# A change to a kernel

A Trainium2 kernel in raw Bass. Each change is traced through the code before it is run; then its result is given, and at the end why.

## The inputs

From the reference program:

~~~python
kernel_name = 'mk_conv_seq_d4_conv_nhwc256_r2_772e75'
~~~

The reference program's inputs, by name, type and shape:

~~~text
x: float32 [2, 32, 32, 128]
L0_conv_qkv_w: float32 [128, 384]
L0_conv_qkv_b: float32 [384]
L0_conv_rpb: float32 [8, 13, 13]
L0_conv_proj_w: float32 [128, 128]
L0_conv_proj_b: float32 [128]
L0_conv_g1_w: float32 [128, 32]
L0_conv_g1_b: float32 [32]
L0_conv_g2_w: float32 [32, 1]
L0_conv_g2_b: float32 [1]
L0_conv_ln_g: float32 [128]
L0_conv_ln_b: float32 [128]
L1_conv_kernel: float32 [3, 3, 128]
L2_conv_Wq: float32 [128, 128]
L2_conv_bq: float32 [128]
L2_conv_Wk: float32 [128, 128]
L2_conv_bk: float32 [128]
L2_conv_Wv: float32 [128, 128]
L2_conv_bv: float32 [128]
L2_conv_gamma: float32 [1]
L3_conv_afno_w1: float32 [2, 16, 8, 64]
L3_conv_afno_b1: float32 [2, 16, 64]
L3_conv_afno_w2: float32 [2, 16, 64, 8]
L3_conv_afno_b2: float32 [2, 16, 8]
L3_conv_wq: float32 [128, 128]
L3_conv_bq: float32 [128]
L3_conv_wk: float32 [128, 128]
L3_conv_bk: float32 [128]
L3_conv_wv: float32 [128, 128]
L3_conv_bv: float32 [128]
L3_conv_lnk_g: float32 [8, 16]
L3_conv_lnk_b: float32 [8, 16]
L3_conv_lnv_g: float32 [8, 16]
L3_conv_lnv_b: float32 [8, 16]
L3_conv_wo: float32 [128, 128]
L3_conv_bo: float32 [128]
L3_conv_w_up: float32 [1024, 128]
L3_conv_b_up: float32 [1024]
L3_conv_w_down: float32 [128, 1024]
L3_conv_b_down: float32 [128]
L3_conv_n1_g: float32 [128]
L3_conv_n1_b: float32 [128]
L3_conv_n2_g: float32 [128]
L3_conv_n2_b: float32 [128]
L3_conv_n3_g: float32 [128]
L3_conv_n3_b: float32 [128]
~~~

## The kernel

This version passes the check below. Parts that the changes do not touch are left out, as marked.

~~~python
from contextlib import ExitStack
import numpy as np
import concourse.bass as bass
from concourse import mybir
F32 = mybir.dt.float32
BF16 = mybir.dt.bfloat16
F32R = mybir.dt.float32r
ALU = mybir.AluOpType
ACT = mybir.ActivationFunctionType
AXIS = mybir.AxisListType
C = 128
IMG, H, W = 2, 32, 32
TOK = H * W
T = IMG * TOK
TILE = 512
NT = T // TILE
NH, HD = 8, 16
HG = 4
NG = NH // HG
NB = IMG * NG
K = 7
# ... lines 22 to 25 left out
QR, QC = 8, 16
# ... lines 27 to 40 left out
HALF = C // 2
# ... lines 42 to 52 left out
def table_at(rb, half):
    at = 0
# ... lines 55 to 62 left out
def shape_constants():
# ... lines 64 to 68 left out
    den = np.zeros((C, C))
# ... lines 70 to 80 left out
    pad = K // 2
    mult = np.ones(H)
# ... lines 83 to 102 left out
    d0 = np.zeros((H, 4, 2, 3, H))
# ... lines 104 to 108 left out
    dg = np.zeros((H, 4, 2, 2, H))
# ... lines 110 to 113 left out
    e0 = np.zeros((2, 2, IMG, H, IMG, 2, H))
    eg = np.zeros((2, 2, IMG, H, IMG, 4, H))
# ... lines 116 to 125 left out
def place_constants():
    at, parts, n = {}, [], 0
    for name, a in shape_constants().items():
        at[name] = (n, a.shape[1])
        parts.append(a.astype(np.float32))
        n += a.shape[1]
    return at, np.ascontiguousarray(np.concatenate(parts, axis=1))
CAT, CONSTS = place_constants()
VEC = ["bq0_0", "bq0_1", "bk0_0", "bk0_1", "pb0", "lng0", "lnb0", "g1b", "g2b"] + [f"kc{i}" for i in range(9)] + \
      [f"b{a}2_{p}" for a in "qk" for p in range(2)] + ["bn2_0", "bn2_1", "ls_q", "ls_k"] + [f"lb{a}_{p}" for a in "qk" for p in range(2)] + ["bv2", "gamma", "n1g", "n1b", "n2g", "n2b", "n3g", "n3b", "bq3", "bk3", "bv3", "bo3", "bdn",
       "lvg", "lvb"] + [f"bup{i}" for i in range(FF)] + [f"ab1_{i}" for i in range(16)] + ["ab2_0", "ab2_1", "bv0"]
VAT = {n: i for i, n in enumerate(VEC)}
W0 = [("wq", 2 * C), ("wk", 2 * C), ("wv", C), ("pw", C), ("pwg0", C), ("pwg1", C), ("g1w", C // 4), ("g2w", C)]
W0E = 5 * C
W2 = [("wq2", 2 * C), ("wk2", 2 * C), ("wn2", 2 * C), ("wv2", C)]
VI = NCH * VB + HD
# ... lines 142 to 173 stand in the diff
    at, n = {}, 0
    for name, w in ws:
        at[name] = (n, w)
        n += w
    return at, n
def build(nc, io):
# ... lines 180 to 183 left out
    with ctx:
# ... lines 185 to 188 left out
        def rounded(name, region, column, shape):
            return nc.alloc_sbuf_tensor_at(name, shape, F32R, offset=start[region] + 4 * column)
        sems = {}
        def sem(name):
            if name not in sems:
                sems[name] = ctx.enter_context(nc.semaphore(name))
            return sems[name]
        ps = ctx.enter_context(nc.psum_tensor("ps", [128, 8, TILE], F32))
# ... lines 197 to 199 left out
        w2 = sb("w2", [C, W2N])
# ... lines 201 to 204 left out
        xt = sb("xt", [C, T])
        pad = sb("pad", [C, IMG, H + 2, W + 2])
        x2 = sb("x2", [C, T])
        r_v = sb("r_v", [C, 4096])
        kd = r_v[:, 2736:2736 + 9 * C].rearrange("p (i n) -> p i n", n=C)
        mx = sb("mx", [C, 64])
        mm16 = sb("mm16", [C, 16])
        r_tab = sb("r_tab", [C, TABN])
        zmaxr = rounded("zmaxr", "r_tab", W3N + 2048, [C, 1024])
        zmax = zmaxr[:, :].bitcast(F32)
        r_stk = sb("r_stk", [C, 12288])
        r_prt = sb("r_prt", [C, 4096])
# ... lines 217 to 221 left out
        def vv(name, n=1):
            return vec[:, VAT[name]:VAT[name] + n]
        def ww(t, at, name):
            o, n = at[name]
            return t[:, o:o + n]
        ident, cen, avg, dens = cc("ident"), cc("cen"), cc("avg"), cc("den")
# ... lines 228 to 231 left out
        vreg = (r_v, r_prt)
# ... lines 233 to 240 left out
        def value_dims(region, first, blocks, rows):
            return region[0:rows, VB * first:VB * (first + blocks)].rearrange("p (n d) -> p n d", d=VS)[:, :, 0:HD]
        def sums_at(region, blocks):
            return region[:, 0:VB * blocks].rearrange("p (n d) -> p n d", d=VS)[:, :, HD]
        stkr = rounded("stkr", "r_stk", 0, [C, 12288])[:, :].rearrange("p (s a e n) -> p s a e n", s=3, a=2, e=2)
        stk3r = rounded("stk3r", "r_tab", 0, [C, 4096])[:, :].rearrange("p (a e n) -> p a e n", a=2, e=2)
        def stack(b):
            return stkr[:, b] if b < 3 else stk3r
        xb = r_prt[:, 0:1024]
        nhi, nlo = rounded("nhi", "r_prt", 1024, [C, 1024]), rounded("nlo", "r_prt", 2048, [C, 1024])
        lw = [rounded(f"lw{i}", "r_prt", 1024 * i, [C, 1024])[:, :].rearrange("p (b n) -> p b n", b=2) for i in range(2)]
        NK = 14 * KCOLS
        score = r_p[:, 0:8 * NK].rearrange("p (s h n) -> p s h n", s=2, h=HG)
        pt = r_p[:, 8 * NK:8 * NK + 6 * TILE].rearrange("p (s n) -> p s n", n=TILE)
        pa2 = r_p[:, :].rearrange("p (s n) -> p s n", s=12)
        oraw = r_o[:, :].rearrange("p (b n) -> p b n", b=NB)
        def piece(region, column):
            return region[:, column:column + TILE]
        def rec(layer, i):
            return piece(r_stk, 8192 + TILE * (i % 4) if i < 4 or layer == 3 else 4096 + TILE * (i - 4))
        def og(i):
            return oraw[:, 2 * (i // 4) + i % 2, tile(i // 2 % 2)]
# ... lines 263 to 265 left out
        ysum = x2[:, :].rearrange("p (t n) -> p t n", n=TILE)
        xwin = x2[:, 0:2 * H * KCOLS]
        g1s = x2[:, 2 * TILE:3 * TILE]
        gz = x2[:, 3 * TILE:4 * TILE]
# ... lines 270 to 279 left out
        tapped = r_tab[:, W3N:W3N + 2048]
# ... lines 281 to 287 left out
        tmp = r_prt[:, 0:2048].rearrange("p (t n) -> p t n", n=TILE)
# ... lines 289 to 303 left out
        csh = r_prt[:, 2 * FT:4 * FT].rearrange("p (b n) -> p b n", b=2)
        cw = r_prt[:, 0:256]
        cwb = r_prt[:, 256:512]
        cbs = r_prt[:, 512:768]
        kvt = r_prt[:, 768:768 + 2 * C].rearrange("p (i n) -> p i n", i=IMG)
        kws = r_prt[:, 1024:1024 + 2 * C].rearrange("p (i n) -> p i n", i=IMG)
        ms = r_prt[:, 1280:1280 + 2 * C].rearrange("p (i n) -> p i n", i=IMG)
        kvx = r_prt[:, 1536:1536 + 6 * C].rearrange("p (i n) -> p i n", n=C)
        rsk = r_prt[:, 2304:2560]
        kc = r_p[:, 0:32 * (C + 1)].rearrange("p (t a n) -> p t a n", a=2, n=C + 1)
        kcm = r_p[:, 0:32 * (C + 1)].rearrange("p (m n) -> p m n", n=C + 1)
        ksum = r_prt[:, 2560:2560 + 2 * C].rearrange("p (i n) -> p i n", i=IMG)
# ... lines 316 to 318 left out
        whi, wlo = rounded("whi", "r_v", 0, [C, 2048]), rounded("wlo", "r_v", 2048, [C, 2048])
        x7hi, x7lo = rounded("x7hi", "r_o", 2048, [C, T]), rounded("x7lo", "r_prt", 0, [C, T])
        hidhi, hidlo = (rounded(n, "r_stk", HRING * TILE * i, [C, HRING, TILE]) for i, n in enumerate(("hidhi", "hidlo")))
# ... lines 322 to 325 left out
        def tile(t):
            return slice(t * TILE, (t + 1) * TILE)
# ... lines 328 to 331 left out
        def up_bias(half, e):
            t, p = up_item(e)
            return vv(f"ab1_{8 * half + 4 * t + p}")
        def mm(out, lhsT, rhs, start=True, stop=True, **kw):
            return nc.tensor.matmul(out, lhsT, rhs, start=start, stop=stop, **kw)
        nblk, fa, acn = [0], [0], [0]
        for u in range(NU):
            nb = len(BLOCKS[unit(u)[1]])
            nblk.append(nblk[-1] + nb)
            fa.append(fa[-1] + nb - 1)
            if u % 4 == 3:
# ... lines 343 to 351 stand in the diff
        @block.sync
        def _(sp):
            sp.dma_start(w0[:, 0:W0E], io["w0"][:, 0:W0E]).then_inc(sem("in_w0"), 16)
            sp.dma_start(xt[:, tile(0)], io["xT"][:, tile(0)]).then_inc(sem("in_x0"), 16)
            sp.dma_start(vec[:, :], io["vec"]).then_inc(sem("in_vec"), 16)
            sp.dma_start(xt[:, tile(1)], io["xT"][:, tile(1)]).then_inc(sem("in_x1"), 16)
            def load_table(rb, half, first, heads):
                o, n = table_at(rb, half)
                cols = slice(o + first * n, o + (first + heads) * n)
                sp.dma_start(r_tab[:, cols], io["tab"][:, cols]).then_inc(sem(f"in_tab{rb}{half}{first // HG}"), 16)
# ... lines 362 to 372 left out
            sp.dma_start(w2[:, :], io["w2"]).then_inc(sem("in_w2"), 16)
            for b in range(1, NB):
                sp.wait_ge(sem("nlo"), b)
                sp.wait_ge(sem("blank"), (4, 12, 8)[b - 1])
                for head in range(HG):
                    pr, e = head // 2, head % 2
                    for a in range(2):
                        rows = slice(64 * a + HD * head, 64 * a + HD * (head + 1))
                        for r in range(3):
                            src = (nlo if r == 2 - a else nhi)[rows, :].bitcast(F32)
                            dst = stack(b)[64 * e + HD * r:64 * e + HD * (r + 1), a, pr, :]
                            sp.dma_start(dst.bitcast(F32), src).then_inc(sem(f"stk2_{b}"), 16)
            sp.wait_ge(sem("exp2"), 2 * PERIODS)
            sp.dma_start(r_tab[:, 0:W3N], io["w3"]).then_inc(sem("in_w3"), 16)
            for t in range(NT):
                sp.wait_ge(sem("y_ready"), t + 1)
                sp.dma_start(io["out"][:, tile(t)], x2[:, tile(t)]).then_inc(sem("out"), 16)
# ... lines 390 to 401 stand in the diff
            def values_2(img, part, bank):
                for c in range(4 * part, 4 * part + 4):
                    o = TOK * img + 128 * c
                    last = mm(ps[:, bank + c // 4, 128 * (c % 4):128 * (c % 4) + 128], x2[:, o:o + 128], ww(w2, W2A, "wv2"))
# ... lines 406 to 410 left out
            def values0(img, j, bank):
                if j == 0:
                    pe.wait_ge(sem("xwin"), 2 * img + 2)
                for i in range(4):
                    block_ = 4 * j + i
                    o = KCOLS * (H * (block_ // 10) + VROWS[block_ % 10])
                    last = mm(ps[0:6 * KCOLS, bank, C * i:C * (i + 1)], xwin[:, o:o + 6 * KCOLS], ww(w0, W0A, "wv"))
                last.then_inc(sem("v0"), 1)
            def denominator(layer, i):
                mm(ps[:, den_bank(layer, i), :], dens, og(i) if layer == 3 else o4(i)).then_inc(sem("den"), 1)
            def heads2(t):
                img, qh = t // 2, t % 2
                pe.wait_ge(sem("og"), 4 * img + 4)
# ... lines 424 to 428 left out
                last.then_inc(sem("hb"), 1)
            def centre(k, t, src, ready):
                pe.wait_ge(sem(ready), t + 1)
                mm(ps[:, cen_bank(k, t), :], cen, src(t)).then_inc(sem("cen"), 1)
            def variance(k, t):
# ... lines 434 to 437 left out
            def norm(k, src, ready):
                for t in range(NT):
                    centre(k, t, src, ready)
# ... lines 441 to 443 left out
            pwg = ww(w0, W0A, "pwg0"), ww(w0, W0A, "pwg1")
            def l0_scores(u):
# ... lines 446 to 450 left out
                first = QC * (H * half + QR * rb)
# ... lines 452 to 470 left out
            def l0_values(u):
# ... lines 472 to 475 left out
                at = 256 * g + 128 * (u // 2 % 2)
# ... lines 477 to 486 left out
            def l0_job(s):
# ... lines 488 to 490 left out
                elif s == 4:
                    pe.wait_ge(sem("vev0"), 5)
                    pe.wait_ge(sem("in_w0b"), 16)
                    mm(ps[:, 7, 0:1], ww(w0, W0A, "pw"), vv("bv0")).then_inc(sem("pbe_mm"), 1)
# ... lines 495 to 518 left out
                elif s in DEN:
# ... lines 520 to 523 left out
                    elif i < 3:
                        pe.wait_ge(sem("sig"), i)
                    else:
                        pe.wait_ge(sem("yg"), 1)
                    denominator(3, i)
                elif s in BC:
                    t = BC[s]
                    if t < 2:
                        pe.wait_ge(sem("gl"), 1)
                        pe.wait_ge(sem("lnd"), t + 1)
# ... lines 534 to 539 left out
                elif s in HB:
                    t = HB[s]
                    pe.wait_ge(sem("og0"), 2 * t + 2)
                    pe.wait_ge(sem("lnd" if t == 0 else "sq"), 3 if t == 0 else 1)
# ... lines 544 to 546 left out
                    mm(ps[:, 7, :], pwg[1], og(2 * t + 1), start=False).then_inc(sem("hb"), 1)
                elif s in CEN:
                    t = CEN[s]
                    pe.wait_ge(sem("y0"), t + 1)
                    if t == 0:
                        pe.wait_ge(sem("lnd"), 4)
# ... lines 553 to 555 left out
                elif s in VAR:
                    t = VAR[s]
                    pe.wait_ge(sem("sq"), t + 1)
                    if t == 0:
                        pe.wait_ge(sem("yg"), 2)
                    else:
                        pe.wait_ge(sem("sig"), 3)
# ... lines 563 to 586 left out
                    l0_turn(s - 1, 2)
                if s + 1 < NU:
                    l0_scores(s + 1)
                l0_job(s)
            pe.wait_ge(sem("tt0"), HG * NU)
# ... lines 592 to 598 stand in the diff
                r0 = 16 * (t % 2) + i // 3
                return mm(ps[:, bank, :], kd[:, k, :], pad[:, t // 2, r0:r0 + 16, i % 3:i % 3 + W], start=k == 0, stop=k == conv_end)
            pe.wait_ge(sem("lnout"), 2)
            for t in range(2):
                for k in range(len(PE_TAPS)):
                    last = tap(t, k, t)
# ... lines 605 to 619 stand in the diff
                    pe.wait_ge(sem("cenb"), 4)
                elif kind == "variance":
                    pe.wait_ge(sem("lv"), 4)
                elif kind == "values":
                    pe.wait_ge(sem("vev2"), 2)
            def l2_first(r, bank):
                b, pr, qh = phase(r // 8)
                qt, kh = r // 2 % 4, r % 2
                if r % 8 == 0:
                    if b:
                        pe.wait_ge(sem(f"stk2_{b}"), 24 * 16)
                    else:
                        pe.wait_ge(sem("sp2"), 2 * pr + 2)
# ... lines 633 to 637 left out
            def l2_turn(m, bank):
                pe.wait_ge(sem("zmax"), m + 1)
                for qt in range(4):
                    o = TILE * (m % 2) + C * qt
                    last = nc.tensor.transpose(ps[:, bank, C * qt:C * (qt + 1)], zmax[:, o:o + C], ident)
                last.then_inc(sem("s1_2"), 1)
            def l2_entry(e):
                kind, i, k = order[e]
                bank = 2 * (slot[e] % 2)
                if slot[e] >= 0 and k == 0:
                    slot_free(slot[e])
                if kind == "first":
# ... lines 650 to 676 stand in the diff
                elif kind == "variance":
                    pe.wait_ge(sem("sq"), 4)
# ... lines 679 to 694 stand in the diff
                elif u > 2:
                    pe.wait_ge(sem("exp2"), u - 2)
                rows = slice(64 * e, 64 * e + PARTS + 2)
                mm(ps[:, l2_bank(u), :], stack(b)[rows, 1, pr, 128 * c:128 * c + 128],
                   stack(b)[rows, 0, pr, tile(qh)]).then_inc(sem("s2_2"), 1)
            def l2_values(j):
                m, c = j // 8, j % 8
                b, pr, qh = phase(m)
                if c == 0:
                    if m:
                        pe.wait_ge(sem("accev2"), m)
                    if m % 8 == 0:
                        pe.wait_ge(sem("vsc"), m // 8 + 1)
# ... lines 708 to 714 left out
            for q in range(PERIODS + AHEAD + 2):
                p = q - AHEAD
                if 0 <= p < PERIODS:
                    l2_second(2 * p)
                if q < PERIODS:
                    first = ends[q - 1] if q else 0
                    l2_entry(first)
                if 0 <= p < PERIODS:
# ... lines 723 to 730 stand in the diff
                denominator(4, i)
            for t in range(NT):
                heads2(t)
            norm(1, lambda t: xt[:, tile(t)], "x3_ready")
            for t in range(NT):
                pe.wait_ge(sem("lnout"), NT + t + 1)
# ... lines 737 to 752 left out
            for m in range(4):
# ... lines 754 to 758 left out
                for j in range(8):
                    for u in range(2):
                        first = (8 * img + j) * C + HALF * half + 32 * u
                        wgt = zt[:, first:first + 32]
# ... lines 763 to 836 left out
            pe.wait_ge(sem("lnout"), 2 * NT + NT)
# ... lines 838 to 849 left out
            pe.wait_ge(sem("kc"), 8)
# ... lines 851 to 857 left out
            for img in range(IMG):
# ... lines 859 to 862 left out
                mm(ps[:, 7, 256 + img:257 + img], kws[:, img, :], vv("bq3")).then_inc(sem("km"), 1)
# ... lines 864 to 897 left out
        def _(act):
            def normalise(layer, items):
                for i in range(items[0], items[-1] + 2):
                    if i <= items[-1]:
                        act.wait_ge(sem("den"), 2 * NT * (layer - 3) + i + 1)
                        nc.scalar.activation(rec(layer, i), ps[:, den_bank(layer, i), :], ACT.Ln).then_inc(sem("lnd"), 1)
                    if i > items[0]:
                        act.wait_ge(sem("lnd"), 2 * NT * (layer - 3) + i)
                        nc.scalar.activation(rec(layer, i - 1), rec(layer, i - 1), ACT.Exp, scale=-1.0).then_inc(sem("rec"), 1)
# ... lines 907 to 909 left out
            def deviation(k, t):
                act.wait_ge(sem("var"), NT * k + t + 1)
                nc.scalar.activation(rss(k, t), ps[:, var_bank(k, t), :], ACT.Ln, bias=eps).then_inc(sem("lv"), 1)
                act.wait_ge(sem("lv"), NT * k + t + 1)
                nc.scalar.activation(rss(k, t), rss(k, t), ACT.Exp, scale=-0.5).then_inc(sem("rs"), 1)
# ... lines 915 to 923 left out
            def keys0(img, n, bank):
                g, t = n // 4, n // 2 % 2
                act.wait_ge(sem("qk0"), 8 * img + n + 1)
                nc.scalar.activation(qk0[:, img, 1, g, tile(t)], ps[:, bank, :], ACT.Identity, bias=vv(f"bk0_{g}")).then_inc(sem("kev"), 1)
# ... lines 928 to 931 left out
            def weights0(u, h):
                n = KR[unit(u)[1]] * KCOLS
                act.wait_ge(sem("tt0"), HG * u + h + 1)
                nc.scalar.activation(score[:, u % 2, h, 0:n], score[:, u % 2, h, 0:n], ACT.Exp,
                                     bias=mx[:, HG * (u % 2) + h:HG * (u % 2) + h + 1], scale=-1.0).then_inc(sem("ex0"), 1)
# ... lines 937 to 954 left out
            def job0(j):
                if j < 4:
                    values0(0, j + 1, 7)
                elif j == 4:
                    act.wait_ge(sem("pbe_mm"), 1)
                    nc.scalar.activation(pbe, ps[:, 7, 0:1], ACT.Identity, bias=vv("pb0")).then_inc(sem("pbe_ready"), 1)
# ... lines 961 to 965 left out
                elif j == G1:
                    act.wait_ge(sem("g1"), 1)
                    nc.scalar.activation(g1s, ps[:, 7, :], ACT.Relu, bias=vv("g1b")).then_inc(sem("g1r"), 1)
                elif j == G2:
                    act.wait_ge(sem("gz"), 1)
                    nc.scalar.activation(gz, gz, ACT.Exp, scale=-1.0).then_inc(sem("ge"), 1)
                    act.wait_ge(sem("ge"), 1)
                    nc.scalar.activation(gz, gz, ACT.Ln, bias=ones[:, 0:1]).then_inc(sem("gl"), 1)
                elif j in DEN:
                    i = DEN[j]
                    act.wait_ge(sem("den"), i + 1)
                    nc.scalar.activation(rec(3, i), ps[:, 7, :], ACT.Ln).then_inc(sem("lnd"), 1)
                    act.wait_ge(sem("lnd"), i + 1)
                    nc.scalar.activation(rec(3, i), rec(3, i), ACT.Exp, scale=-1.0).then_inc(sem("rec"), 1)
                elif j in BC:
                    t = BC[j]
                    act.wait_ge(sem("gb"), t + 1)
                    nc.scalar.activation(gate[:, t, :], ps[:, 7, :], ACT.Exp, scale=-1.0).then_inc(sem("sig"), 1)
# ... lines 984 to 987 left out
                elif j in VAR:
                    t = VAR[j]
                    act.wait_ge(sem("var"), t + 1)
                    nc.scalar.activation(rss(0, t), ps[:, 7, :], ACT.Ln, bias=eps).then_inc(sem("lv"), 1)
                    act.wait_ge(sem("lv"), t + 1)
                    nc.scalar.activation(rss(0, t), rss(0, t), ACT.Exp, scale=-0.5).then_inc(sem("rs"), 1)
# ... lines 994 to 1018 left out
                if s < NU:
                    weights0(s, 3)
                if s % 4 == 1 and s > 4:
                    take0(s // 4 - 1)
# ... lines 1023 to 1045 stand in the diff
                    act.wait_ge(sem("np2"), 2 * i)
# ... lines 1047 to 1053 stand in the diff
                    nc.scalar.activation(sq1, t1b, ACT.Square).then_inc(sem("sq"), 2)
                elif kind == "variance" and k:
                    act.wait_ge(sem("var"), 4)
                    nc.scalar.activation(sq1.rearrange("p (b n) -> p b n", b=2), ps[:, bank:bank + 2, :], ACT.Ln, bias=eps).then_inc(sem("lv"), 2)
                    act.wait_ge(sem("lv"), 4)
                    nc.scalar.activation(sq1, sq1, ACT.Exp, scale=-0.5).then_inc(sem("rs"), 2)
                elif kind == "values" and k:
# ... lines 1061 to 1066 left out
            def weights2(u):
# ... lines 1068 to 1070 left out
                nc.scalar.activation(pa2[:, u % 12, :], ps[:, l2_bank(u), :], ACT.Exp).then_inc(sem("exp2"), 1)
# ... lines 1072 to 1074 left out
            for q in range(1, PERIODS + AHEAD):
# ... lines 1076 to 1080 left out
                if q <= PERIODS:
                    for e in range(ends[q - 2] if q > 1 else 0, ends[q - 1]):
# ... lines 1083 to 1085 left out
            take2(PH - 1)
            normalise(4, range(2 * NT))
            for t in range(NT):
                act.wait_ge(sem("hb"), NT + t + 1)
                nc.scalar.activation(tmp[:, t, :].rearrange("p (b n) -> p b n", b=2), ps[:, 2 * t:2 * t + 2, 0:256], ACT.Identity,
                                     bias=gb2, scale=vv("gamma")).then_inc(sem("gx"), 1)
# ... lines 1092 to 1108 left out
            def shrink_in(q):
# ... lines 1110 to 1113 left out
                nc.scalar.activation(tsh[:, q % 2, 0:n], ps[:, 6 + q % 2, 0:n], ACT.Identity, bias=vv(f"ab2_{half}")).then_inc(sem("tsh"), 1)
# ... lines 1115 to 1139 left out
            for j in range(8):
                act.wait_ge(sem("kc"), j + 1)
                nc.scalar.activation(ksq[:, 512 * j:512 * j + 512].rearrange("p (m n) -> p m n", n=C), kcm[:, 4 * j:4 * j + 4, 0:C], ACT.Square).then_inc(sem("ksq"), 1)
            for i in range(2):
                s = slice(128 * i, 128 * i + 128)
                act.wait_ge(sem("kvar"), 4 * (i + 1))
                nc.scalar.activation(rsk[:, s], rsk[:, s], ACT.Ln, bias=eps, scale=1.0 / DH_G).then_inc(sem("klv"), 1)
                act.wait_ge(sem("klv"), i + 1)
                nc.scalar.activation(rsk[:, s], rsk[:, s], ACT.Exp, scale=-0.5).then_inc(sem("krs"), 1)
            for img in range(IMG):
# ... lines 1150 to 1153 left out
                nc.scalar.activation(bvecs[:, img:img + 1], ps[:, 7, 256 + img:257 + img], ACT.Identity, bias=vv("bo3")).then_inc(sem("km_ev"), 1)
            norm(3)
            for cnt in range(FF * NT):
                act.wait_ge(sem("up"), cnt + 1)
                if cnt >= GRING:
                    act.wait_ge(sem("hidlo"), cnt - GRING + 1)
                nc.scalar.activation(hidraw[:, cnt % GRING, :], ps[:, cnt % 6, :], ACT.Gelu, bias=vv(f"bup{cnt % FF}")).then_inc(sem("gelu"), 1)
# ... lines 1161 to 1172 stand in the diff
                elif m == 0:
                    dve.wait_ge(sem("zero_max"), 1)
                v.tensor_scalar(zr[:, :, PARTS], w, -1.0, None, ALU.mult).then_inc(sem("zhi"), 1)
                dve.wait_ge(sem("zhi"), m + 1)
                v.scalar_tensor_tensor(zr[:, :, PARTS + 1], w, -1.0, z[:, :, PARTS], ALU.mult, ALU.subtract).then_inc(sem("zmax"), 1)
            def high2(j):
                pr, a, bank = j // 2, 1 - j % 2, PJ[j]
                dve.wait_ge(sem("low2"), j + 1)
                v.scalar_tensor_tensor(stkr[:, 0, a, pr, :].rearrange("p (b n) -> p b n", b=2), ps[:, bank:bank + 2, :], vv(f"b{'qk'[a]}2_{pr}"),
                                       lw[j % 2].bitcast(F32),
                                       ALU.add, ALU.subtract).then_inc(sem("sp2"), 1)
            def l2_entry(e):
                kind, i, k = order[e]
                bank = 2 * (slot[e] % 2)
# ... lines 1187 to 1201 stand in the diff
                    v.scalar_tensor_tensor(x2[:, TOK:T].rearrange("p (b n) -> p b n", b=2), ps[:, 4:6, :], pbe, gate[:, 2:4, :],
                                           ALU.add, ALU.mult).then_inc(sem("yg"), 2)
                elif kind == "centred":
                    dve.wait_ge(sem("cen"), 4)
                    bank = 2 * (slot[at["centre", 0, 0]] % 2)
                    v.tensor_copy(t1b.rearrange("p (b n) -> p b n", b=2), ps[:, bank:bank + 2, :]).then_inc(sem("cenb"), 2)
            def normalised(layer, items):
                for i in items:
                    dve.wait_ge(sem("rec"), 2 * NT * (layer - 3) + i + 1)
                    v.tensor_tensor(o4(i), o4(i), rec(layer, i), ALU.mult)\
                        .then_inc(sem("og"), 1)
            def norm(k, g, b, out, tiles=range(NT)):
                for t in tiles:
                    dve.wait_ge(sem("rs"), NT * k + t + 1)
                    centred = t1s(k, t) if k == 0 else ps[:, cen_bank(k, t), :]
                    v.scalar_tensor_tensor(t1s(k, t), centred, vv(g), rss(k, t), ALU.mult, ALU.mult).then_inc(sem("ng"), 1)
                    dve.wait_ge(sem("ng"), NT * k + t + 1)
                    dst, src = out(t), t1s(k, t)
                    if len(dst.shape) == 3:
                        src = src.rearrange("p (r c) -> p r c", c=W)
                    v.tensor_scalar(dst, src, vv(b), None, ALU.add).then_inc(sem("lnout"), 1)
            dve.wait_ge(sem("in_vec"), 16)
            v.tensor_scalar(gb2, vv("bv2"), vv("gamma"), None, ALU.mult).then_inc(sem("gb2"), 1)
            def taps():
                dve.wait_ge(sem("lnout"), 2)
                dst = x2[:, 0:TOK].rearrange("p (r c) -> p r c", c=W)
                for j, i in enumerate(DVE_TAPS):
                    src = pad[:, 0, i // 3:i // 3 + H, i % 3:i % 3 + W]
                    if j == 0:
                        v.tensor_scalar(dst, src, vv(f"kc{i}"), None, ALU.mult).then_inc(sem("tap"), 1)
                    else:
                        dve.wait_ge(sem("tap"), j)
                        v.scalar_tensor_tensor(dst, src, vv(f"kc{i}"), dst, ALU.mult, ALU.add).then_inc(sem("tap"), 1)
            def add_taps(t):
                dve.wait_ge(sem("tap"), len(DVE_TAPS))
                dve.wait_ge(sem("conv"), t + 1)
                v.tensor_tensor(x2[:, tile(t)], ps[:, t, :], x2[:, tile(t)], ALU.add).then_inc(sem("x2_ready"), 1)
            def norm0(tiles):
                norm(0, "lng0", "lnb0", lambda t: pad[:, t // 2, 1 + 16 * (t % 2):17 + 16 * (t % 2), 1:1 + W], tiles)
            def queries0(img, n, bank):
# ... lines 1242 to 1244 left out
                v.tensor_scalar(out, ps[:, bank, :].rearrange("p (r f c) -> p r f c", f=2, c=QC), vv(f"bq0_{g}"), float(HD) ** -0.5, ALU.add, ALU.mult).then_inc(sem("qev"), 1)
            def scores0(u, h):
# ... lines 1247 to 1257 left out
                v.tensor_tensor_reduce(score[:, u % 2, h, 0:n], ps[:, h, 0:n], table(rb, half, HG * g + h),
                                       -1.0, 3.0e38, ALU.add, ALU.min, mx[:, i:i + 1]).then_inc(sem("tt0"), 1)
# ... lines 1260 to 1265 left out
            def gated0(t):
                dve.wait_ge(sem("hb"), t + 1)
                dve.wait_ge(sem("sig"), t + 1)
                v.scalar_tensor_tensor(x2[:, tile(t)], ps[:, 7, :], pbe, gate[:, t, :], ALU.add, ALU.mult).then_inc(sem("yg"), 1)
            def job0(j):
# ... lines 1271 to 1273 left out
                elif j == G2:
                    dve.wait_ge(sem("g2"), 1)
                    v.tensor_scalar(gz, ps[:, 7, :], vv("g2b"), -87.0, ALU.add, ALU.max).then_inc(sem("gz"), 1)
# ... lines 1277 to 1314 left out
            for t in range(NT):
                dve.wait_ge(sem("gx"), t + 1)
                v.tensor_tensor(xt[:, tile(t)], tmp[:, t, :], x2[:, tile(t)], ALU.add).then_inc(sem("x3_ready"), 1)
            norm(1, "n1g", "n1b", lambda t: x3n[:, tile(t)])
            for t in range(NT):
                dve.wait_ge(sem("fb"), t + 1)
                dst = a1.rearrange("p (i j h f) -> p i j h f", i=IMG, j=8, h=H)[:, t // 2, :, 16 * (t % 2):16 * (t % 2) + 16, :]
                v.tensor_copy(dst, ps[:, 4 + t, :].rearrange("p (h j f) -> p j h f", j=8, f=4)).then_inc(sem("fb_ev"), 1)
            for img in range(IMG):
# ... lines 1324 to 1326 left out
                v.tensor_copy(s[:, 3:KX, img, :], ps[:, (5, 6, 7, 0)[m], 0:448].rearrange("p (k h) -> p k h", h=H)).then_inc(sem("fdD"), 1)
            dve.wait_ge(sem("fdA"), 4)
            for img in range(IMG):
                m = 2 * img + 1
                v.tensor_copy(s[:, 0:3, img, :], ps[:, 4, 96 * m:96 * m + 96].rearrange("p (k h) -> p k h", h=H)).then_inc(sem("fdD"), 1)
# ... lines 1332 to 1337 left out
            for q in range(6):
                half, (o, n) = q // 3, ftiles[q % 3]
                for m in range(1, 8, 2):
# ... lines 1341 to 1343 left out
                    v.tensor_scalar(hid[:, q % 2, m, 0:n], ps[:, (8 * q + m) % 6, 0:n], up_bias(half, m), 0.0,
                                    ALU.add, ALU.max).then_inc(sem("ahD"), 1)
# ... lines 1346 to 1354 left out
            for t in range(NT):
                dve.wait_ge(sem("bd"), t + 1)
                v.tensor_tensor(x4[:, tile(t)], ps[:, 4 + t, :], x3n[:, tile(t)], ALU.add).then_inc(sem("x4a"), 1)
                dve.wait_ge(sem("x4a"), t + 1)
                v.tensor_tensor(x4[:, tile(t)], x4[:, tile(t)], xt[:, tile(t)], ALU.add).then_inc(sem("x4_ready"), 1)
            norm(2, "n2g", "n2b", lambda t: h5[:, tile(t)])
            for a, b in enumerate(("bk3", "bv3")):
                v.tensor_scalar(cbs[:, 128 * a:128 * a + 128], cc("cenhead"), vv(b), None, ALU.mult).then_inc(sem("cbs"), 1)
            dve.wait_ge(sem("gw_ev"), 2)
            bias2 = cwb.rearrange("p (a n) -> p a n", a=2).unsqueeze(1).to_broadcast([C, 2, 2, C])
            for j in range(8):
                dve.wait_ge(sem("gk"), j + 1)
                v.tensor_tensor(kc[:, 2 * j:2 * j + 2, :, 0:C], ps[:, j, :].rearrange("p (t a n) -> p t a n", t=2, a=2), bias2, ALU.add).then_inc(sem("kc"), 1)
            for j in range(8):
                dve.wait_ge(sem("ksq"), j + 1)
                v.tensor_reduce(rsk[:, 32 * j:32 * j + 32], ksq[:, 512 * j:512 * j + 512].rearrange("p (g d) -> p g d", d=DH_G),
                                AXIS.X, ALU.add).then_inc(sem("kvar"), 1)
            for j in range(8):
# ... lines 1373 to 1375 left out
                v.tensor_tensor(kv_, kv_, rs_, ALU.mult).then_inc(sem("kn"), 1)
# ... lines 1377 to 1381 left out
            done = [0]
            def step(ins):
                done[0] += 1
                ins.then_inc(sem("kvchain"), 1)
                dve.wait_ge(sem("kvchain"), done[0])
            lkg, lkb = ww(r_tab, W3A, "lkg"), ww(r_tab, W3A, "lkb")
            for img in range(IMG):
# ... lines 1389 to 1396 left out
                v.tensor_tensor(kvt[:, img, :], kvx[:, 5, :], cc("kvmask"), ALU.mult).then_inc(sem("kvt"), 1)
# ... lines 1398 to 1402 left out
            for t in range(NT):
                dve.wait_ge(sem("lnout"), 3 * NT + t + 1)
# ... lines 1405 to 1423 left out
        def _(pool):
# ... lines 1425 to 1439 left out
            g.memset(pad[:, :, :, :], 0.0).then_inc(sem("pad0"), 1)
            pool.wait_ge(sem("in_id"), 16)
            pool.wait_ge(sem("in_vec"), 16)
            for k, i in enumerate(PE_TAPS):
                if i == 4:
                    g.tensor_copy(kd[:, k, :], ident).then_inc(sem("kd"), 1)
                else:
                    g.tensor_scalar(kd[:, k, :], ident, vv(f"kc{i}"), None, ALU.mult).then_inc(sem("kd"), 1)
# ... lines 1448 to 1451 left out
            def normalised0(i):
                pool.wait_ge(sem("rec"), i + 1)
                g.tensor_tensor(og(i), og(i), rec(3, i), ALU.mult).then_inc(sem("og0"), 1)
            def residual0(t):
                pool.wait_ge(sem("yg"), t + 1)
                g.tensor_tensor(ysum[:, t, :], x2[:, tile(t)], xt[:, tile(t)], ALU.add).then_inc(sem("y0"), 1)
# ... lines 1458 to 1464 left out
            g.memset(zmax, 0.0).then_inc(sem("zero_max"), 1)
# ... lines 1466 to 1475 left out
            pool.wait_ge(sem("in_cst"), 16)
            pool.wait_ge(sem("pv0"), nblk[NU])
            pool.wait_ge(sem("lnout"), 2)
            for img in range(IMG):
# ... lines 1480 to 1485 stand in the diff
                pool.wait_ge(sem("vev2"), img + 1)
                if img == 0:
                    pool.wait_ge(sem("vsum2"), 4)
                dims = values2(img)[:, :, :, 0:HD]
                g.tensor_tensor(dims, dims, cc("mult").unsqueeze(2).unsqueeze(3).to_broadcast([C, NCH, NH, HD]), ALU.mult).then_inc(sem("vsc"), 1)
            def natural(b):
                pool.wait_ge(sem("xb"), b)
                pool.wait_ge(sem("blank"), blanks[0])
                if b > 1:
                    pool.wait_ge(sem(f"stk2_{b - 1}"), 24 * 16)
                g.tensor_copy(nhi[:, :], xb).then_inc(sem("nhi"), 1)
                pool.wait_ge(sem("nhi"), b)
                g.tensor_tensor(nlo[:, :], xb, nhi[:, :].bitcast(F32), ALU.subtract).then_inc(sem("nlo"), 1)
            def taps():
                dst = x2[:, TOK:T].rearrange("p (r c) -> p r c", c=W)
                src = [pad[:, 1, i // 3:i // 3 + H, i % 3:i % 3 + W] for i in range(9)]
                pool.wait_ge(sem("rs"), 4)
                pool.wait_ge(sem("pad0"), 1)
                g.tensor_tensor(t1b, t1b, sq1, ALU.mult).then_inc(sem("ng"), 2)
# ... lines 1505 to 1525 stand in the diff
            natural(2)
            weighted(1)
            natural(3)
            pool.wait_ge(sem("in_w3"), 16)
            for half in range(2):
                g.tensor_scalar(aw1[:, half, 0, :, :], aw1[:, half, 0, :, :], cc("sign"), None, ALU.mult).then_inc(sem("aw1s"), 1)
            pool.wait_ge(sem("aw1s"), 2)
            for half in range(2):
                g.tensor_scalar(aw2[:, half, 1, :, 0:16], aw2[:, half, 1, :, 0:16], -1.0, None, ALU.mult).then_inc(sem("aw_signed"), 1)
            pool.wait_ge(sem("pv2"), PERIODS)
# ... lines 1536 to 1539 left out
            pool.wait_ge(sem("lnout"), 3 * NT)
            g.memset(kc[:, :, 0, C:C + 1], 1.0).then_inc(sem("kc_ones"), 1)
    return
def bias_table(rpb):
    s = window(W)
    parts = []
    for rb, k0, rows in TABS:
        for half in range(2):
            t = np.full((QR, QC, NH, rows, KCOLS), NEG, rpb.dtype)
            c0 = (W - KCOLS) * half
# ... lines 1550 to 1555 left out
            parts.append(t.reshape(QR * QC, -1))
    return np.ascontiguousarray(np.concatenate(parts, axis=1))
def pack(**a):
    f = np.float32
    heads = np.zeros((NG, 128, C), f)
    for g in range(NG):
        for h in range(HG):
            heads[g, 32 * h:32 * h + HD] = a["L0_conv_proj_w"][64 * g + HD * h:64 * g + HD * (h + 1)]
# ... lines 1564 to 1626 left out
    w1, w2 = a["L3_conv_afno_w1"], a["L3_conv_afno_w2"]
# ... lines 1628 to 1663 left out
~~~

## The check

Each version is built for the chip and then run in the instruction-level simulator with its race detector on. The run must end, and the outputs must be finite and agree with the reference within bounds. A version can fail by a data race, a semaphore race, a deadlock, NaN or inf, wrong values, a read of memory that it has not written, or a refusal by the build. The simulator fills memory that was never written with NaN and refuses most reads of bytes that still belong to an earlier tile. The race detector takes semaphore waits and drains, with what follows from them, as order. Queue order serves between TensorE's matmuls and transposes, except in the row-tile case below; on another engine it does not order a compute instruction's write after an earlier compute instruction's read, whatever the distance. It also counts as data races, when nothing orders them, two engines on one PSUM bank and 32-partition quadrant, reads included; two matmuls from different row tiles of one tiling mode into one bank and quadrant; and two Pool instructions in which different Q7 cores both read or both write the same 16 partitions, the cores being counted from each operand's start partition. A wait on an engine's compute instruction covers its earlier compute instructions. Most reads of SBUF or PSUM bytes last written under another tensor's name are refused, padding included.

## Change 1, to the kernel above

~~~diff
--- before.py
+++ after.py
@@ -142,32 +142,35 @@
 PH = 4 * NB
 PERIODS = 8 * PH
 AHEAD = 12
-L2_JOBS = {0: (("den", 4, 1), ("den", 5, 1)), 1: (("den", 6, 1), ("den", 7, 1)), 2: (("values", 0, 2),), 3: (("proj", 2, 1),), 5: (("proj", 3, 1),),
-           7: (("nproj", 1, 2),), 8: (("heads", 0, 2),), 10: (("gated", 0, 1),), 15: (("centre", 0, 2),), 16: (("centred", 0, 1),),
-           19: (("variance", 0, 2),), 44: (("nproj", 2, 2),), 47: (("values", 1, 2),), 60: (("nproj", 3, 2),)}
-LOOSE = (("den", 4), ("den", 5), ("den", 6), ("den", 7), ("values", 0), ("proj", 2), ("proj", 3), ("nproj", 1), ("heads", 0), ("gated", 0), ("centred", 0))
+L2_JOBS = {0: (("heads", 2, 1),), 1: (("heads", 3, 1),), 2: (("gated", 0, 1), ("nproj", 1, 1)), 3: (("nproj", 1, 2),),
+           4: (("values", 0, 1),), 5: (("values", 0, 2),), 6: (("proj", 2, 1),), 7: (("proj", 2, 2),), 8: (("proj", 3, 1),), 9: (("proj", 3, 2),),
+           10: (("centre", 0, 2),), 11: (("centred", 0, 1),), 14: (("variance", 0, 2),),
+           21: (("tap", 0, 1),), 22: (("tap", 1, 1),), 23: (("tap", 2, 1),), 24: (("tap", 3, 1),),
+           42: (("nproj", 2, 2),), 45: (("values", 1, 2),), 60: (("nproj", 3, 2),)}
+LOOSE = ("heads", "gated", "proj", "centred", "tap")
 def phase(m):
     return m // 4, m // 2 % 2, m % 2
 def l2_order():
     order, ends = [], []
-    for r in range(PERIODS):
-        order.append(("first", r, 0))
+    for r in range(PERIODS + 2):
+        if r < PERIODS:
+            order.append(("first", r, 0))
         if r % 8 == 1 and r > 8:
             order.append(("max", r // 8 - 1, 0))
         for kind, i, parts in L2_JOBS.get(r, ()):
-            order += [(kind, i, k) for k in range(parts)]
-        if r == PERIODS - 1:
-            order.append(("max", PH - 1, 0))
+            order += [(kind, i, k) for k in (range(parts) if r > 9 else (parts - 1,))]
         ends.append(len(order))
-    slot, done, at, c, p = [], [], {}, -1, 0
+    slot, done, freed, at, c, p, f = [], [], [], {}, -1, 0, 0
     for kind, i, k in order:
-        loose = (kind, i) in LOOSE
+        loose = kind in LOOSE or (kind, i) in (("values", 0), ("nproj", 1))
         c += not (loose or k)
         p += kind in ("first", "max")
+        f += kind == "max" or kind == "first" and i % 8 < 7
         slot.append(-1 if loose else c)
         done.append(p)
+        freed.append(f)
         at[kind, i, k] = len(slot) - 1
-    return order, slot, done, at, ends
+    return order, slot, done, freed, at, ends
 W3 = [("wq3", C), ("wk3", C), ("wv3", C), ("wo3", C), ("lkg", C), ("lkb", C), ("aw1", 2048), ("aw2", 512),
       ("wup", 1024), ("wdn", 1024)]
 def places(ws):
@@ -343,9 +346,10 @@
                 acn.append(acn[-1] + (1 if nb == 3 else 2))
         QK1, V1, G1, G2 = 5, 13, 18, 19
         DEN, BC, HB, CEN, VAR = {20: 0, 22: 1, 24: 2, 26: 3}, {21: 0, 23: 1, 31: 2, 33: 3}, {25: 0, 28: 1}, {27: 0, 30: 1}, {29: 0, 32: 1}
-        order, slot, taken, at, ends = l2_order()
+        order, slot, taken, freed, at, ends = l2_order()
         conv_end = len(PE_TAPS) - 1
         PJ = (4, 6, 6, 4)
+        TAPS1 = (0, 1, 2, 3)
         def l2_bank(u):
             tail = u - 16 * (PH - 1)
             return 4 + u % 3 if tail < 0 else tail % 7
@@ -390,12 +394,10 @@
             sp.wait_ge(sem("out"), 16 * NT)
         @block.tensor
         def _(pe):
-            def project2(j, bank):
+            def project2(j, t):
                 pr, a = j // 2, 1 - j % 2
                 o = W2A[("wq2", "wk2")[a]][0] + C * pr
-                for t in range(2):
-                    last = mm(ps[:, bank + t, :], w2[:, o:o + C], x2[:, tile(t)])
-                last.then_inc(sem("pj2"), 1)
+                mm(ps[:, PJ[j] + t, :], w2[:, o:o + C], x2[:, tile(t)]).then_inc(sem("pj2"), 1)
             def natural2(b, t, bank):
                 o = W2A["wn2"][0] + C * (b % NG)
                 mm(ps[:, bank + t, :], w2[:, o:o + C], x2[:, tile(2 * (b // NG) + t)]).then_inc(sem("np2"), 1)
@@ -592,7 +594,10 @@
             pe.wait_ge(sem("ptA"), fa[NU])
             pe.wait_ge(sem("ptD"), NU)
             pe.wait_ge(sem("acc0"), acn[-1])
-            pe.wait_ge(sem("sig"), NT)
+            for i in range(4, 8):
+                if i == 7:
+                    pe.wait_ge(sem("sig"), NT)
+                denominator(3, i)
             pe.wait_ge(sem("kd"), len(PE_TAPS))
             def tap(t, k, bank):
                 i = PE_TAPS[k]
@@ -605,15 +610,19 @@
                 last.then_inc(sem("conv"), 1)
             pe.wait_ge(sem("in_w2"), 16)
             pe.wait_ge(sem("x2_ready"), 2)
+            pe.wait_ge(sem("lnd"), 8)
             for j in range(2):
-                project2(j, PJ[j])
+                for t in range(2):
+                    project2(j, t)
             def slot_free(c):
                 if c < 2:
                     return
                 e = slot.index(c - 2)
                 kind, i, k = order[e]
-                if kind in ("first", "max"):
-                    pe.wait_ge(sem("p1"), taken[e])
+                if kind == "first" and i % 8 == 7:
+                    pe.wait_ge(sem("zmax"), i // 8 + 1)
+                elif kind in ("first", "max"):
+                    pe.wait_ge(sem("p1"), freed[e])
                 elif kind == "nproj":
                     pe.wait_ge(sem("xb"), i)
                 elif kind == "centre":
@@ -650,27 +659,23 @@
                     l2_first(i, bank)
                 elif kind == "max":
                     l2_turn(i, bank)
-                elif kind == "den":
-                    pe.wait_ge(sem("sp2"), 1 if i < 6 else 2)
-                    denominator(3, i)
                 elif kind == "proj":
-                    if i == 2:
-                        pe.wait_ge(sem("lnd"), 8)
-                    else:
+                    if k == 0 and i == 2:
+                        pe.wait_ge(sem("xb"), 1)
+                    elif k == 0:
                         pe.wait_ge(sem("vev2"), 1)
-                    project2(i, PJ[i])
+                    project2(i, k)
                 elif kind == "nproj":
                     if i == 1:
-                        pe.wait_ge(sem("sp2"), 3)
+                        pe.wait_ge(sem("sp2"), 2)
                     elif i == 2:
                         pe.wait_ge(sem("x2b"), 1)
                     natural2(i, k, bank if i > 1 else 6)
                 elif kind == "heads":
-                    t = 2 + k
-                    pe.wait_ge(sem("sp2"), 4)
-                    pe.wait_ge(sem("og0"), 2 * t + 2)
-                    mm(ps[:, 4 + k, :], pwg[0], og(2 * t), stop=False)
-                    mm(ps[:, 4 + k, :], pwg[1], og(2 * t + 1), start=False).then_inc(sem("hb"), 1)
+                    pe.wait_ge(sem("sp2"), 1)
+                    pe.wait_ge(sem("og0"), 2 * i + 2)
+                    mm(ps[:, 2 + i, :], pwg[0], og(2 * i), stop=False)
+                    mm(ps[:, 2 + i, :], pwg[1], og(2 * i + 1), start=False).then_inc(sem("hb"), 1)
                 elif kind == "centre":
                     pe.wait_ge(sem("y0"), 4)
                     mm(ps[:, bank + k, :], cen, ysum[:, 2 + k, :]).then_inc(sem("cen"), 1)
@@ -679,16 +684,15 @@
                     mm(ps[:, bank + k, :], avg, sqs(0, 2 + k)).then_inc(sem("var"), 1)
                 elif kind == "values":
                     if i == 0 and k == 0:
-                        pe.wait_ge(sem("lnd"), 6)
+                        pe.wait_ge(sem("yg"), 4)
                     values_2(i, k, bank if i else 4)
             def l2_second(u):
                 m, c, e = u // 16, u // 2 % 8, u % 2
                 b, pr, qh = phase(m)
                 if u % 16 == 0:
-                    pe.wait_ge(sem("p1"), taken[at["max", m, 0]])
+                    pe.wait_ge(sem("p1"), freed[at["max", m, 0]])
                 if u == 0:
-                    pe.wait_ge(sem("yg"), 4)
-                    pe.wait_ge(sem("xb"), 1)
+                    pe.wait_ge(sem("sp2"), 4)
                 tail = u - 16 * (PH - 1)
                 if tail >= 0:
                     pe.wait_ge(sem("exp2"), u - 6 if tail > 6 or tail < 4 else u - tail)
@@ -723,8 +727,8 @@
                     l2_second(2 * p + 1)
                 if p >= 2:
                     l2_values(p - 2)
-                if q < PERIODS:
-                    for e in range(first + 1, ends[q]):
+                if q < PERIODS + 2:
+                    for e in range(first + 1 if q < PERIODS else ends[q - 1], ends[q]):
                         l2_entry(e)
             pe.wait_ge(sem("accev2"), PH)
             for i in range(2 * NT):
@@ -1023,23 +1027,25 @@
             job0(NU + 1)
             def low2(j):
                 pr, a, bank = j // 2, 1 - j % 2, PJ[j]
-                act.wait_ge(sem("pj2"), j + 1)
+                act.wait_ge(sem("pj2"), 2 * j + 2)
                 if j > 1:
                     act.wait_ge(sem("sp2"), j - 1)
+                if j == 2:
+                    act.wait_ge(sem("nlo"), 1)
                 nc.scalar.activation(lw[j % 2], ps[:, bank:bank + 2, :], ACT.Identity,
                                      bias=vv(("lbq_", "lbk_")[a] + str(pr)), scale=vv(("ls_q", "ls_k")[a])).then_inc(sem("low2"), 1)
+            act.wait_ge(sem("og0"), 4)
+            for i in range(4, 8):
+                act.wait_ge(sem("den"), i + 1)
+                nc.scalar.activation(rec(3, i), ps[:, i, :], ACT.Ln).then_inc(sem("lnd"), 1)
+                act.wait_ge(sem("lnd"), i + 1)
+                nc.scalar.activation(rec(3, i), rec(3, i), ACT.Exp, scale=-1.0).then_inc(sem("rec"), 1)
             for j in range(2):
                 low2(j)
             def l2_entry(e):
                 kind, i, k = order[e]
                 bank = 2 * (slot[e] % 2)
-                if kind == "den":
-                    act.wait_ge(sem("og0"), 4)
-                    act.wait_ge(sem("den"), i + 1)
-                    nc.scalar.activation(rec(3, i), ps[:, i, :], ACT.Ln).then_inc(sem("lnd"), 1)
-                    act.wait_ge(sem("lnd"), i + 1)
-                    nc.scalar.activation(rec(3, i), rec(3, i), ACT.Exp, scale=-1.0).then_inc(sem("rec"), 1)
-                elif kind == "proj":
+                if kind == "proj" and k:
                     low2(i)
                 elif kind == "nproj" and k:
                     at_ = bank if i > 1 else 6
@@ -1047,7 +1053,7 @@
                     if i > 1:
                         act.wait_ge(sem("nlo"), i - 1)
                     else:
-                        act.wait_ge(sem("sp2"), 4)
+                        act.wait_ge(sem("sp2"), 2)
                     nc.scalar.activation(xb.rearrange("p (b n) -> p b n", b=2), ps[:, at_:at_ + 2, :], ACT.Identity, bias=vv(f"bn2_{i % NG}")).then_inc(sem("xb"), 1)
                 elif kind == "centred":
                     act.wait_ge(sem("cenb"), 4)
@@ -1161,12 +1167,13 @@
         @block.vector
         def _(dve):
             v = nc.vector
-            def maxima(m):
-                mc, w = mx[:, 16 * (m % 2):16 * (m % 2) + 16], mm16[:, 0:8]
+            def maxima(m, bank):
+                w = ps[:, bank, 0:8]
                 half = slice(TILE * (m % 2), TILE * (m % 2 + 1))
                 z, zr = (a[:, half].rearrange("p (g x) -> p g x", x=64) for a in (zmax, zmaxr))
-                dve.wait_ge(sem("p1"), taken[at["first", 8 * m + 7, 0]])
-                v.tensor_tensor(w, mc[:, 0:8], mc[:, 8:16], ALU.max).then_inc(sem("m16"), 1)
+                dve.wait_ge(sem("p1"), freed[at["first", 8 * m + 7, 0]])
+                dve.wait_ge(sem("p8"), m + 1)
+                v.tensor_reduce(w, mx[:, 16 * (m % 2):16 * (m % 2) + 16].rearrange("p (k g) -> p g k", k=2), AXIS.X, ALU.max).then_inc(sem("m16"), 1)
                 dve.wait_ge(sem("m16"), m + 1)
                 if m > 1:
                     dve.wait_ge(sem("s1_2"), taken[at["max", m - 2, 0]])
@@ -1187,15 +1194,23 @@
                 if kind == "first":
                     dve.wait_ge(sem("s1_2"), taken[e])
                     o = 16 * (i // 8 % 2) + 8 * (i % 2) + i // 2 % 4 * 2
-                    v.tensor_reduce(mx[:, o:o + 2], ps[:, bank:bank + 2, :], AXIS.X, ALU.max).then_inc(sem("p1"), 1)
+                    v.tensor_reduce(mx[:, o:o + 2], ps[:, bank:bank + 2, :], AXIS.X, ALU.max).then_inc(sem("p1" if i % 8 < 7 else "p8"), 1)
                     if i % 8 == 7:
-                        maxima(i // 8)
+                        maxima(i // 8, bank)
                 elif kind == "max":
                     b, pr, qh = phase(i)
                     dve.wait_ge(sem("s1_2"), taken[e])
                     v.tensor_tensor(stack(b)[:, 0, pr, tile(qh)], ps[:, bank, :], stack(b)[:, 0, pr, tile(qh)].bitcast(F32), ALU.add).then_inc(sem("p1"), 1)
-                elif kind == "proj":
+                elif kind == "proj" and k:
                     high2(i)
+                elif kind == "tap":
+                    dst = x2[:, TOK:T].rearrange("p (r c) -> p r c", c=W)
+                    src = [pad[:, 1, a // 3:a // 3 + H, a % 3:a % 3 + W] for a in (TAPS1[i], 4)]
+                    if i == 0:
+                        dve.wait_ge(sem("lnout"), 4)
+                    else:
+                        dve.wait_ge(sem("tap1"), i)
+                    v.scalar_tensor_tensor(dst, src[0], vv(f"kc{TAPS1[i]}"), dst if i else src[1], ALU.mult, ALU.add).then_inc(sem("tap1"), 1)
                 elif kind == "gated":
                     dve.wait_ge(sem("hb"), 4)
                     dve.wait_ge(sem("sig"), 4)
@@ -1480,6 +1495,7 @@
                 g.memset(r_v[:, VI * (img + 1) - HD:VI * (img + 1)], 0.0).then_inc(sem("vsum2"), 1)
             for img in range(IMG):
                 g.tensor_copy(values2(img)[:, :, :, HD], cc("mult").unsqueeze(2).to_broadcast([C, NCH, NH])).then_inc(sem("vsum2"), 1)
+            pool.wait_ge(sem("x2_ready"), 2)
             for i in range(4, 8):
                 normalised0(i)
             def weighted(img):
@@ -1505,21 +1521,20 @@
                 pool.wait_ge(sem("ng"), 4)
                 g.tensor_scalar(pad[:, 1, 1:1 + H, 1:1 + W], t1b.rearrange("p (r c) -> p r c", c=W), vv("lng0"), vv("lnb0"),
                                 ALU.mult, ALU.add).then_inc(sem("lnout"), 2)
-                pool.wait_ge(sem("lnout"), 4)
-                g.tensor_copy(dst, src[4]).then_inc(sem("tap1"), 1)
-                done = 1
-                for j, i in enumerate((0, 1, 2, 3, 5, 6, 7, 8)):
+                pool.wait_ge(sem("tap1"), len(TAPS1))
+                rest = [i for i in range(9) if i != 4 and i not in TAPS1]
+                for j, i in enumerate(rest):
                     w = tapped[:, TOK * (j % 2):TOK * (j % 2 + 1)].rearrange("p (r c) -> p r c", c=W)
                     if j > 1:
-                        pool.wait_ge(sem("tap1"), 2 * j - 1)
-                    g.tensor_scalar(w, src[i], vv(f"kc{i}"), None, ALU.mult).then_inc(sem("tap1"), 1)
-                    pool.wait_ge(sem("tap1"), 2 * j + 2)
-                    g.tensor_tensor(dst, dst, w, ALU.add).then_inc(sem("x2b" if j == 7 else "tap1"), 1)
-            weighted(0)
-            natural(1)
+                        pool.wait_ge(sem("tapped"), 2 * j - 2)
+                    g.tensor_scalar(w, src[i], vv(f"kc{i}"), None, ALU.mult).then_inc(sem("tapped"), 1)
+                    pool.wait_ge(sem("tapped"), 2 * j + 1)
+                    g.tensor_tensor(dst, dst, w, ALU.add).then_inc(sem("x2b" if i == 8 else "tapped"), 1)
             pool.wait_ge(sem("yg"), 4)
             g.tensor_tensor(x2[:, TOK:T], x2[:, TOK:T], xt[:, TOK:T], ALU.add).then_inc(sem("y0"), 2)
-            pool.wait_ge(sem("y0"), 4)
+            natural(1)
+            weighted(0)
+            pool.wait_ge(sem("vsc"), 1)
             blank(2)
             pool.wait_ge(sem("blank"), blanks[0])
             taps()
~~~

### Trace

1. The hunks in order.
   - L2_JOBS, LOOSE and `l2_order`: jobs move; split parts are single entries for r ≤ 9; order has PERIODS+2 = 130 rounds; new count `freed`.
   - `TAPS1` is added.
   - `project2` works per tile; `pj2` now counts tiles.
   - PE issues `denominator(3, 4..7)` (banks 4-7) before the convolution; `lnd` 8 now gates projection 0.
   - `slot_free` uses `zmax` and `freed`.
   - The PE branches proj, nproj, heads, values and `l2_second` get new waits on `xb`, `sp2`, `yg`.
   - The PE guard on the `l2_entry` calls becomes `q < PERIODS + 2`.
   - ACT: `low2` waits `pj2` 2j+2, and `nlo` 1 for j = 2; den 4..7 comes first; the xb write for i = 1 waits `sp2` 2, formerly 4.
   - DVE: `maxima` puts w in PSUM; new semaphore `p8`; new tap jobs.
   - Pool: `x2_ready` wait; `natural(1)` and `weighted(0)` after y0; four taps remain, on semaphore `tapped`.

2. Schedule counts. NB = 4, PH = 16, PERIODS = 128. Max m is at r = 8m+9: max 0 at r = 9, max 15 at r = 129, inside 130. On PE, `range(first + 1 if q < PERIODS else ends[q-1], ends[q])` covers rounds 128 and 129. `l2_second(240)` is issued at q = 132, after max 15. ACT stops at round 127 but has no branch for max. The DVE driver loop is left out; nothing printed shows that it misses max 15.

3. `freed`: does `p1` still match? "first" increments `p1` only if i % 8 < 7, otherwise `p8`; max increments `p1`. `f` adds exactly those. For first 7, freed = 7 and `maxima(0)` waits `p1` 7 and `p8` 1, both earlier on DVE. For first 15, max 0 lies before it, so freed = 15 = 14 firsts + 1 max. The counts agree.

4. w in PSUM. `w = ps[:, bank, 0:8]` is fp32, written by `tensor_reduce` from SBUF. Its view "p (k g) -> p g k" gives [128, 8, 2] and result [128, 8]. The later `scalar_tensor_tensor` takes w from PSUM and `z` from SBUF, so it has only one PSUM tensor input, as the Trainium skill's PSUM page requires. Can PE overwrite the bank early? `slot_free` for i % 8 == 7 waits `zmax` i//8+1, which the last reader increments. Closed.

5. Denominators in banks 4-7. The waits on `ptA`, `ptD` and `acc0` precede i = 4..6, and `sig` 4 precedes bank 7. ACT waits `og0` 4 before reusing the rec slots, since i % 4 repeats. Projection 0 writes banks 4-5 after `lnd` 8, when every Ln has read its bank. Closed.

6. Banks in the early rounds.
   - Heads write banks 4 and 5 after `sp2` 1 (projection 0 evacuated).
   - Values 0 reuse 4-5 after `yg` 4.
   - Projection 3 takes 4-5 after `vev2` 1.
   - nproj 1 takes 6-7 after `sp2` 2; projection 2 takes 6-7 after `xb` 1.
   - `l2_second(0)` uses bank 4 after `sp2` 4.

   Each earlier evacuation is named by a wait.

7. Pool and DVE taps. DVE tap 0 waits `lnout` 4, which follows the pad write and, through `rs` and `cen`, PE's read of ysum. Taps 1..3 wait `tap1` 1..3; Pool waits `tap1` 4. `rest` = 5, 6, 7, 8; trip j = 0 makes `tapped` 1 and 2; j = 1 waits 3; j = 2 waits 2 before reusing w, then 5; j = 3 waits 4, then 7 and increments `x2b`. The counts work out. Replacing the `y0` 4 wait by `vsc` 1 waits on a later Pool instruction, which covers y0 and the rec reads before `blank(2)`.

8. The r_prt buffers, whose order of use has changed. `xb = r_prt[:, 0:1024]`; `nhi` is at column 1024, `nlo` at 2048; `lw{i}` is at column 1024 * i. So lw0 is xb's bytes and lw1 is exactly nhi's bytes. Formerly the xb write waited `sp2` 4, so all four lw uses ended before `natural(1)`. It now waits `sp2` 2, so projections 2 and 3 come after xb.

9. Is lw0 safe in `low2(2)`? `act.wait_ge(sem("nlo"), 1)` follows Pool's last read of xb. Closed for lw0.

10. Is lw1 safe in `low2(3)`? It writes r_prt columns 1024..2047. The readers of nhi are Pool's subtraction, ordered by `nlo` 1 through ACT's earlier wait, and the SP DMAs: `src = (nlo if r == 2 - a else nhi)[rows, :]`, for b = 1 issued after `nlo` 1 and `blank` 4. There are 4 × 2 × 3 = 24 of them, each adding 16 to `stk2_1`; 16 read nhi.

    The printed waits of `low2(3)` are `pj2` 8 and `sp2` 2, then nothing. PE's projection 3 waits `vev2` 1, an ACT evacuation of the values. `nlo` 1 releases the DMAs; it does not say that they have read. The waits on `stk2_1` (24 × 16) are in `natural(2)` and in PE's first r = 32, both later than r = 9. The DMA skill page places completion only at the full semaphore count, so no order follows from issue.

11. Could a slot or another chain supply that order? ACT's path from `low2(2)` to `low2(3)` passes `sp2` 1 and 2, the `pj2` chain and maxima or first rounds of b = 0, none of which reads stack 1. Pool's `weighted(0)` and `blank(2)` do not wait for `stk2_1` in the printed lines. So ACT's write of lw1 and the DMA reads of nhi are unordered, on 4 KiB per partition. If the write lands first, the DMA would read bytes under another name, and the stack for b = 1 would be corrupted too.

12. Deadlock check: `low2(2)` needs `nlo` 1, which needs `xb` 1 (r = 3), `yg` 4 (r = 2) and Pool's rec 8, all earlier. `weighted(0)` needs `vev2` 1 from r = 5, and `vsc` 1 is first needed at q = 14. No cycle appears.

13. Weighing: the other suspicions close on the printed waits; the lw1/nhi overlap stands on every schedule as an unordered pair, and the race detector should meet it early in layer 2. A refused read of nhi bytes is only a timing-dependent alternative. The forecast is a data race.

Verdict before the run: it fails with a data race (chance of passing: 6 in 100).

### Result

The version failed with a data race.

~~~text
RaceCondition: Single-core race (core 0)
WRITE(lw1_55) without proper synchronization with prior op READ(nhi_52) that updates stk2_1 to 32, but this WRITE only waited on stk2_1 >= 0. The prior op is SDMA packets on HWDGE queue of SP (qSPDynamicHW) engines 0,1,2,3,4,5,6,7,8,9,10,11,12,13,14,15 (#18 on engine 0).
Prior Instruction I-85 :  SP DMACopy out=[dt.float32@stkr_50_set+200704:[[12288, 16], [1, 1024]]] in=[dt.float32@nhi_52_set:[[1024, 16], [1, 1024]]] queue=qSPDynamicHW mode=Copy oob_is_err=True cce_op=AluOpType.bypass single_packet=False ant_dge_precooked=False  update:S[stk2_1]+=16
Current Instruction I-4580 : ACT Activation wait:S[sp2]>=2 out=[dt.float32r@lw1_55_set:[[1024, 128], [1, 1024]]] in=[dt.float32@ps_set+2048:[[4096, 128], [1, 1024]], dt.float32@vec_set+27:[[72, 128], [1, 1]], dt.float32@vec_set+24:[[72, 128], [1, 1]], 0] func=ActivationFunctionType.Identity  update:S[low2]++1
~~~

## Trying a fix

Step 10 found it: I-4580, `low2(3)` writing lw1_55 after `sp2` 2, races I-85, an SP copy reading nhi_52 that takes `stk2_1` to 32. ACT can wait for all 24 copies, count 384.

~~~diff
--- before.py
+++ after.py
@@ -1033,4 +1033,6 @@
                 if j == 2:
                     act.wait_ge(sem("nlo"), 1)
+                if j == 3:
+                    act.wait_ge(sem("stk2_1"), 24 * 16)
                 nc.scalar.activation(lw[j % 2], ps[:, bank:bank + 2, :], ACT.Identity,
                                      bias=vv(("lbq_", "lbk_")[a] + str(pr)), scale=vv(("ls_q", "ls_k")[a])).then_inc(sem("low2"), 1)
~~~

The full count of 384 puts every read of `nhi` before the `lw1` write. The copies need `nlo` 1 and `blank` 4, neither of which depends on projection 3, so no cycle is expected. Later `xb` and `nhi` writes follow `sp2` 4 through `l2_second(0)`. The remaining risk is a second race hidden by this one, chiefly among the moved jobs whose buffers, such as `t1b` and `sq1`, are placed in left-out lines. Chance of passing: 77 in 100.

The patched version passed the check.

The run confirms that ACT's wait for 384 removes the race with no deadlock or second fault; a chip was not tried. It cures the fault: `low2(3)` no longer overlaps the `b = 1` copies. The `nlo` copies are waited for as well, since all 24 share `stk2_1`. The same wait in PE's branch before projection 3 would serve too. That the copies' `blank` 4 needs nothing later rested on left-out lines.

## Why change 1 failed

The deciding rule is in the Trainium skill's DMA page: only the full semaphore count says that a DMA's data has moved. `nlo` 1 releases the copies and orders nothing after their reads. Before the change, ACT's `sp2` 4 ahead of `xb` for i = 1 ended all four `lw` uses before `natural(1)` wrote `nhi`. A chip could copy `low2(3)` values into stack 1; not run.

The trace in hindsight. The forecast before the run was right, and by the real cause. Steps 8 and 10 decided it and hold. The recounts agree: 24 copies, 16 from `nhi`, `freed` 15, `tapped` up to 7. Step 2 rested on the left-out DVE driver loop, and step 11 on the unprinted body of `blank`; the message settles step 11, since no wait on `stk2_1` reached the write. The lw0/`xb` overlap of step 9 still stands in the patched version, which passes with it; `nlo` 1 orders it. No second fault showed.

To carry over. When a wait is lowered so that work moves past a reuse of the same region, list every tensor at those columns and check that the new write comes, directly or through other waits, after the full completion count of every DMA that reads them. DMAs may share one semaphore if the wait is for their whole total, as 384 is here; the semaphore that released the DMAs does not serve.
